# A change to a kernel

A Trainium2 kernel in raw Bass. Each change is traced through the code before it is run; then its result is given, and at the end why.

## The inputs

From the reference program:

~~~python
kernel_name = 'mk_vit_tower_d1_tok_img512_r4_8607b3'
~~~

The reference program's inputs, by name, type and shape:

~~~text
x: float32 [128, 3, 64, 64]
L0_tok_w: float32 [128, 768]
L0_tok_b: float32 [128]
L0_attn_qkv_w: float32 [384, 128]
L0_attn_proj_w: float32 [128, 128]
L0_attn_proj_b: float32 [128]
L0_ffn_router_w: float32 [128, 8]
L0_ffn_router_b: float32 [8]
L0_ffn_Wi: float32 [8, 128, 512]
L0_ffn_Wh: float32 [8, 128, 512]
L0_ffn_b: float32 [8, 512]
L0_ffn_Wo: float32 [8, 128, 128]
L0_ffn_bo: float32 [8, 128]
~~~

## The kernel

This version passes the check below. Parts that the changes do not touch are left out, as marked.

~~~python
from contextlib import ExitStack
import concourse.bass as bass
from concourse import mybir
ALU = mybir.AluOpType
ACT = mybir.ActivationFunctionType
AX_X = mybir.AxisListType.X
F32 = mybir.dt.float32
F16 = mybir.dt.float16
I32 = mybir.dt.int32
P = 128
IMAGES = 128
PATCHES = 16
TOKENS = IMAGES * PATCHES
KCH = 6
HEADS, DH = 8, 16
EXPERTS, TOPK = 8, 2
GATES = 4 * P
ROW_TILES = 4
SUPER = ROW_TILES * P
NSUPER = TOKENS // SUPER
TILES = NSUPER * ROW_TILES
STREAMS = 2
ROUNDS = NSUPER // STREAMS
LN_EPS = 1e-5
RSQRT_GUESS = float(0x5F3759DF)
NEWTON = 3
BIG = 3.0e38
TINY = 2.0 ** -100
W_TOP = 1024.0
EXPONENT = 0x7F800000
TWICE_BIAS = float(254 << 23)
IN_HI, IN_LO, HID_HI, HID_LO = range(4)
SEQ = EXPERTS * TOPK * PATCHES
HALF = SEQ // 2
UNROLL = P // PATCHES
BODIES = IMAGES // UNROLL
C_IDENT = 0
C_BAND = 128
C_OWN = 160
C_RANK = 166
C_COLS = 174
def vit_moe_lstm_kernel(nc, patches, tok_w, tok_b, qkv_w, proj_w, proj_b, router_w, router_b,
                        w_in, w_hid, gate_b, w_out, out_b, consts, out):
    with ExitStack() as ctx:
        def sb(name, shape, dt=F32):
            return ctx.enter_context(nc.sbuf_tensor(name, shape, dt))
        def sem(name):
            return ctx.enter_context(nc.semaphore(name))
        quads = [ctx.enter_context(nc.psum_tensor(f"quad{z}", [P, 4, 512], F32)) for z in range(2)]
        gate_bank = [[quads[0][:, 2 * g + par, :] for par in range(2)] for g in range(2)]
        turned = [quads[1][:, g, :] for g in range(2)]
        yT_bank, y_bank = (quads[1][:, 2 + n, 0:P] for n in range(2))
        cst = sb("cst", [P, C_COLS])
        ident = cst[:, C_IDENT:C_IDENT + P]
        tokw = sb("tokw", [P, KCH, P])
        tokb = sb("tokb", [P, 1])
        qkvw = sb("qkvw", [P, 3, P])
        projw = sb("projw", [P, P])
        projb = sb("projb", [P, P])
        rw_sb = sb("rw_sb", [P, EXPERTS])
        rb_sb = sb("rb_sb", [P, EXPERTS])
        w16 = sb("w16", [P, EXPERTS, 4, GATES], F16)
        stage = sb("stage", [P, 3, GATES])
        big = sb("big", [P, 2, GATES])
        scl = sb("scl", [P, 10])
        unscale8 = sb("unscale8", [P, EXPERTS])
# ... lines 67 to 73 left out
        sizes = {"pt": KCH * SUPER, "hT": SUPER, "h1": SUPER, "xn": SUPER, "xnT": SUPER, "qT": SUPER,
                 "kx": 2 * SUPER, "vt": SUPER, "s_a": SUPER, "s_b": SUPER, "s_e": SUPER, "s_p": SUPER,
                 "axT": 2 * SUPER, "oT": SUPER}
        work = sb("work", [P, sum(sizes.values())])
        B = []
        for flat in (work[:, :], mix[:, :, :].rearrange("p e n -> p (e n)")):
            at, one = 0, {}
            for name, size in sizes.items():
# ... lines 82 to 91 left out
        sti = sb("sti", [P, STREAMS, ROW_TILES], I32)
        bn = sb("bn", [P, STREAMS, ROW_TILES, 6])
        lg = sb("lg", [P, 6, TILES, EXPERTS])
        rt = sb("rt", [P, 8, TILES])
        ck = sb("ck", [P, TILES, 4 * EXPERTS])
        maskT = big[:, :, :].rearrange("p a n -> p (a n)").bitcast(F16)
        xm = sb("xm", [P, 2, 2, SEQ], F16)
        h16 = sb("h16", [P, 2, 2, SEQ], F16)
        hs = sb("hs", [P, 2, SEQ])
        gt = work[:, 0:12 * P].rearrange("p (g n) -> p g n", g=2)
        prod = work[:, 12 * P:16 * P].rearrange("p (g n) -> p g n", g=2)
        thc = sb("thc", [P, 2, P])
        hc = sb("hc", [P, SEQ])
        mst = sb("mst", [P, 2, 2 * SEQ], F16)
        yT = work[:, 24 * P:25 * P]
        cst_s = work[:, 4 * SUPER:4 * SUPER + 4 * SEQ].rearrange("p (h n) -> p h n", h=2)
        scr_c = nc.dram_tensor("scr_c", [IMAGES, 16, PATCHES], F32).ap()
        scr_m = nc.dram_tensor("scr_m", [IMAGES, 16, PATCHES], F16).ap()
        names = """const_in w_small_in w_out_in stage_in stage_free diff_ready top_ready top_done prep_done w_ready
            xT_ready zeroed xm_ready ones_ready passed dve_done tok_w_in routed gap_ready gexp_ready ck_ready yT_psum yT_ready y_psum y_ready y_out""".split()
        S = {n: sem(n) for n in names}
        names = """patches_in patches_first embedded hT_ready h1_tr h1_ready xn_ready xn_tr xnT_ready qkv_ready q_copied v_copied
            kx_ready scores_ready split_ready shifted exp_ready p_ready ax_ready axT_ready heads_ready oT_ready proj_ready h2_ready
            xn2_ready xn2_tr xn2T_ready xT_hi xT_lo router_ready ck_tr ckT_ready
            gates_ready ifg_ready o_ready c_ready tr_ready thc_ready h_ready hid_ready low_ready hc_done mixed m_in c_in prod_ready
            scr_stored""".split()
        pair = {n: [sem(f"{n}{z}") for z in range(2)] for n in names}
        block = ctx.enter_context(nc.Block())
        patches_v = patches.rearrange("(c p) n -> p c n", p=P)
        out_v = out.rearrange("(t p) c -> p t c", p=P)
        @block.sync
        def _(sp):
            def load_patches(z, i):
                tokens = bass.ds((i * STREAMS + z) * SUPER, SUPER)
                for chunks, arrived in ((slice(0, KCH // 2), "patches_first"), (slice(KCH // 2, KCH), "patches_in")):
                    sp.dma_start(B[z]["pt"][:, chunks, :], patches_v[:, chunks, tokens]
                                 ).then_inc(pair[arrived][z], 16)
            sp.dma_start(tokw[:, :, :], tok_w.rearrange("(c p) n -> p c n", p=P)).then_inc(S["tok_w_in"], 16)
            load_patches(0, 0)
            sp.dma_start(tokb[:, :], tok_b).then_inc(S["w_small_in"], 16)
# ... lines 132 to 138 left out
            def load_expert(e):
                for dst, src in ((stage[1:P, 0, :], w_in[bass.ds(e, 1), 1:P, :]),
                                 (stage[0:1, 0, :], gate_b[bass.ds(e, 1), :].unsqueeze(1)),
                                 (stage[:, 1, :], w_hid[bass.ds(e, 1), :, :])):
                    sp.dma_start(dst, src.rearrange("e p n -> (e p) n")).then_inc(S["stage_in"], 16)
                sp.dma_start(stage[1:P, 2, :], w_in[bass.ds(e, 1), 0, :].rearrange("e n -> (e n)")
                             .partition_broadcast(P - 1)).then_inc(S["stage_in"], 16)
# ... lines 146 to 155 left out
            def load_masks(n, half):
                src = scr_m[bass.ds(2 * n, 2), :, :].rearrange("s k b -> (s k b)")
                sp.dma_start(mst[1:P, half, :], src.partition_broadcast(P - 1)).then_inc(pair["m_in"][half], 16)
            def load_weights(n, half):
                src = scr_c[bass.ds(2 * n, 2), :, :].rearrange("s k b -> (s k b)")
                sp.dma_start(cst_s[:, half, :], src.partition_broadcast(P)).then_inc(pair["c_in"][half], 16)
            def store_tile(t, n):
                sp.wait_ge(S["y_ready"], n)
                sp.sem_inc(S["passed"])
                sp.dma_start(out_v[:, bass.ds(t, 1), :], h2[:, bass.ds(t, 1), :]).then_inc(S["y_out"], 16)
            def store_routing(n):
                z, window = n % STREAMS, slice(n * SUPER, (n + 1) * SUPER)
                sp.wait_ge(pair["ckT_ready"][z], n // STREAMS + 1)
                for scr, src in ((scr_m, maskT[16:32, window]), (scr_c, ckT[0:16, window])):
                    sp.dma_start(scr[bass.ds(n * 32, 32), :, :].rearrange("s k b -> k s b"),
                                 src.rearrange("k (s b) -> k s b", b=PATCHES)).then_inc(pair["scr_stored"][z], 16)
# ... lines 172 to 180 left out
            for z in range(STREAMS):
                sp.wait_ge(pair["scr_stored"][z], 32 * ROUNDS)
            def steps(j, first, last):
                for u in range(0, UNROLL, 4):
                    if last and u == UNROLL - 4:
                        break
                    s, n = j * UNROLL + u, j * (UNROLL // 2) + (u // 2 + 2)
                    sp.wait_ge(S["xm_ready"], s + 2)
                    load_masks(n, 0)
                    sp.wait_ge(S["xm_ready"], s + 4)
                    load_masks(n + 1, 1)
                    sp.wait_ge(pair["hc_done"][1], s + 2 + 2)
                    sp.sem_inc(S["passed"])
                    load_weights(n, 0)
                    sp.wait_ge(pair["hc_done"][1], s + 4 + 2)
                    sp.sem_inc(S["passed"])
                    load_weights(n + 1, 1)
                if not first:
                    store_tile(j - 1, j + 1)
# ... lines 200 to 206 left out
        def _(pe):
            def tiles(z, bank):
                return [quads[z][:, bank, t * P:(t + 1) * P] for t in range(ROW_TILES)]
            def turn_rows(z, bank, rows, ready):
                for t in range(ROW_TILES):
                    m = pe.transpose(tiles(z, bank)[t], rows[t], ident)
                m.then_inc(pair[ready][z], 1)
            def embed(z, i):
                for c in range(KCH):
                    if c % (KCH // 2) == 0:
                        pe.wait_ge(pair["patches_in" if c else "patches_first"][z], (i + 1) * 16)
                    m = pe.matmul(quads[z][:, 0, :], tokw[:, c, :], B[z]["pt"][:, c, :],
                                  start=c == 0, stop=c == KCH - 1)
                m.then_inc(pair["embedded"][z], 1)
            def warm_up(z, times):
                for _ in range(times):
                    pe.matmul(quads[z][:, 2, :], tokw[:, 0, :], tokw[:, 1:5, :], start=True, stop=True)
# ... lines 224 to 227 left out
            pe.wait_ge(S["const_in"], 16)
            def attention(i, last):
                for z in range(STREAMS):
                    pe.wait_ge(pair["hT_ready"][z], i + 1)
# ... lines 232 to 244 left out
                for z in range(STREAMS):
# ... lines 246 to 250 left out
                    for t in range(ROW_TILES):
                        for c in range(4):
                            for j in range(4):
                                tok = slice(t * P + 32 * j, t * P + 32 * j + 32)
                                m = pe.matmul(quads[z][32 * j:32 * j + 32, c, t * 64:(t + 1) * 64],
                                              qT[32 * c:32 * c + 32, tok], kx[32 * c:32 * c + 32, :, tok],
                                              start=True, stop=True)
                    m.then_inc(pair["scores_ready"][z], 1)
                if not last:
                    pe.wait_ge(pair["split_ready"][0], i + 1)
                    embed(0, i + 1)
                pe.wait_ge(pair["split_ready"][1], i + 1)
                pe.wait_ge(pair["exp_ready"][0], i * 2 + 2)
                if last:
                    warm_up(1, KCH)
                else:
                    embed(1, i + 1)
                for z in range(STREAMS):
                    vt, axT = B[z]["vt"], B[z]["axT"].rearrange("p (r q) -> p r q", q=32)
                    if not last:
                        pe.wait_ge(pair["hT_ready"][z], i + 2)
                    pe.wait_ge(pair["axT_ready"][z], i + 1)
                    pe.sem_inc(S["passed"])
                    for t in range(ROW_TILES):
                        for j in range(4):
                            for c in range(4):
                                b0 = c * 8 + t * 2
                                m = pe.matmul(quads[z][32 * c:32 * c + 32, j, t * 64:(t + 1) * 64],
                                              vt[32 * j:32 * j + 32, t, 32 * c:32 * c + 32],
                                              axT[32 * j:32 * j + 32, b0:b0 + 2, :], start=True, stop=True)
# ... lines 281 to 290 left out
                for z in range(STREAMS):
                    pe.wait_ge(pair["xn2T_ready"][z], i + 1)
                    for t in range(ROW_TILES):
                        m = pe.matmul(quads[z][:, 2, t * EXPERTS:(t + 1) * EXPERTS],
                                      B[z]["xnT"][:, t * P:(t + 1) * P], rw_sb[:, :], start=True, stop=True)
                    m.then_inc(pair["router_ready"][z], 1)
# ... lines 297 to 300 left out
            for n in range(NSUPER):
                z, bank = n % STREAMS, 2 + n // STREAMS
                for t in range(ROW_TILES):
                    m = pe.transpose(tiles(z, bank)[t][0:4 * EXPERTS, :], ck[:, n * ROW_TILES + t, :], ident)
                m.then_inc(pair["ck_tr"][z], 1)
            def gates(g, par):
                return gate_bank[g][par]
            def from_inputs(g, s, par, passes=range(3)):
                pe.wait_ge(S["xm_ready"], s + 1)
                for n in passes:
                    part, w = ((0, IN_HI), (0, IN_LO), (1, IN_HI))[n]
                    for q in range(4):
                        e = 4 * g + q
                        pe.matmul(gates(g, par)[32 * q:32 * q + 32], xm[:, par, part, 32 * e:32 * e + 32],
                                  w16[:, e, w, :], start=n == 0, stop=False)
            def from_hidden(g, s, par, passes=range(3)):
                for n in passes:
                    part, w = ((0, HID_HI), (0, HID_LO), (1, HID_HI))[n]
                    if n == 0:
                        pe.wait_ge(pair["h_ready"][g], s + 1)
                    if n == 2:
                        pe.wait_ge(pair["low_ready"][g], s + 1)
                    for q in range(4):
                        e = 4 * g + q
                        m = pe.matmul(gates(g, par)[32 * q:32 * q + 32], h16[:, 1 - par, part, 32 * e:32 * e + 32],
                                      w16[:, e, w, :], start=False, stop=n == 2)
                if n == 2:
                    m.then_inc(pair["gates_ready"][g], 1)
            def turn(g, s):
                pe.wait_ge(pair["o_ready"][g], s + 1)
                pe.transpose(turned[g][:, 0:P], gt[:, g, 3 * P:4 * P], ident)
                pe.wait_ge(pair["c_ready"][g], s + 1)
                pe.transpose(turned[g][:, P:2 * P], gt[:, g, 4 * P:5 * P], ident).then_inc(pair["tr_ready"][g], 1)
            pe.wait_ge(S["w_ready"], 1)
            pe.wait_ge(S["zeroed"], 1)
            for z in range(STREAMS):
                pe.wait_ge(pair["ckT_ready"][z], ROUNDS)
            from_inputs(0, 0, 0)
            from_inputs(1, 0, 0)
            from_hidden(0, 0, 0)
            def output(t, operands):
                tokens = bass.ds(t * P, P)
                for n in operands:
                    if n == 0:
                        pe.wait_ge(S["yT_ready"], t + 1)
                        for g in range(2):
                            pe.wait_ge(pair["mixed"][g], t * UNROLL + (UNROLL + 1))
                        pe.matmul(yT_bank, bo2[:, :], ckT[0:2 * EXPERTS, tokens], start=True, stop=False)
                    else:
                        m = pe.matmul(yT_bank, wo[:, n - 1, :], mix[:, n - 1, tokens], start=False, stop=n == EXPERTS)
                if EXPERTS in operands:
                    m.then_inc(S["yT_psum"], 1)
            def turn_output(t):
                pe.wait_ge(S["yT_ready"], t + 2)
                pe.wait_ge(S["y_ready"], t + 1)
                pe.transpose(y_bank, yT, ident).then_inc(S["y_psum"], 1)
            OUTPUT_AT = [(0, 1), (2,), (3,), (4,), (5,), (6,), (7, 8), ()]
            def steps(j, first, last):
                for u in range(UNROLL):
                    s, par = j * UNROLL + u, u % 2
                    end = last and u == UNROLL - 1
                    if not end:
                        from_inputs(0, s + 1, 1 - par, (0,))
                    if not first:
                        output(j - 1, OUTPUT_AT[u])
                        if u == UNROLL - 1:
                            turn_output(j - 1)
                    from_hidden(1, s, par)
                    if not end:
                        from_inputs(0, s + 1, 1 - par, (1, 2))
                    turn(0, s)
                    if not end:
                        from_inputs(1, s + 1, 1 - par)
                        from_hidden(0, s + 1, 1 - par, (0,))
                    turn(1, s)
                    if not end:
                        from_hidden(0, s + 1, 1 - par, (1, 2))
            steps(0, True, False)
            with pe.Fori(1, BODIES - 1) as j:
                steps(j, False, False)
            steps(BODIES - 1, False, True)
            output(BODIES - 1, range(EXPERTS + 1))
            turn_output(BODIES - 1)
        @block.scalar
        def _(act):
            def copy(z, i, after, dst, bank, ready):
                act.wait_ge(pair[after][z], i + 1)
                act.activation(dst, quads[z][:, bank, :], ACT.Copy).then_inc(pair[ready][z], 1)
            def own_head(z, dst, src, n, scale=C_OWN):
                return act.activation(dst, src, ACT.Identity, scale=cst[:, scale + n:scale + n + 1])
            act.wait_ge(S["w_small_in"], 16 * 6)
            act.wait_ge(S["const_in"], 16)
            def embedding(z, i):
                act.wait_ge(pair["embedded"][z], i + 1)
                act.activation(B[z]["hT"], quads[z][:, 0, :], ACT.Identity, bias=tokb[:, 0:1]
                               ).then_inc(pair["hT_ready"][z], 1)
            for z in range(STREAMS):
                embedding(z, 0)
            def attention(i, last):
                for z in range(STREAMS):
                    copy(z, i, "h1_tr", B[z]["h1_f"], 1, "h1_ready")
                for z in range(STREAMS):
                    copy(z, i, "xn_tr", B[z]["xnT"], 2, "xnT_ready")
                for z in range(STREAMS):
                    act.wait_ge(pair["qkv_ready"][z], i + 1)
                    own_head(z, B[z]["kx"][:, 0, :], quads[z][:, 1, :], 0)
                    own_head(z, B[z]["kx"][:, 1, :], quads[z][:, 1, :], 1).then_inc(pair["kx_ready"][z], 1)
                for z in range(STREAMS):
                    act.wait_ge(pair["scores_ready"][z], i + 1)
                    s_all = quads[z][:, :, 0:256].rearrange("p c (r i k) -> p c r i k", i=2, k=PATCHES)
                    for n, dst in enumerate(("s_b", "s_e")):
                        ins = own_head(z, B[z][dst].rearrange("p (c r k) -> p c r k", c=4, k=PATCHES),
                                       s_all[:, :, :, n, :], n + 2)
                    ins.then_inc(pair["split_ready"][z], 1)
                for w in range(2):
                    for z in range(STREAMS):
                        act.wait_ge(pair["shifted"][z], i * 2 + (w + 1))
                        act.activation(B[z]["s_e"], B[z]["s_b"], ACT.Exp).then_inc(pair["exp_ready"][z], 1)
                    if w == 0 and not last:
                        embedding(0, i + 1)
                for z in range(STREAMS):
# ... lines 422 to 426 left out
                    ins.then_inc(pair["ax_ready"][z], 1)
                if not last:
                    embedding(1, i + 1)
                for z in range(STREAMS):
                    act.wait_ge(pair["h2_ready"][z], i + 1)
                    act.activation(h2[:, bass.ds((i * STREAMS + z) * ROW_TILES, ROW_TILES), :], B[z]["h1"], ACT.Copy)
                for z in range(STREAMS):
                    copy(z, i, "xn2_tr", B[z]["xnT"], 1, "xn2T_ready")
                    act.wait_ge(pair["xn2T_ready"][z], i + 1)
                    act.activation(xT[:, 0, bass.ds((i * STREAMS + z) * SUPER, SUPER)], B[z]["xnT"], ACT.Copy
                                   ).then_inc(pair["xT_hi"][z], 1)
            with act.Fori(0, ROUNDS - 1) as i:
                attention(i, False)
            attention(ROUNDS - 1, True)
            act.wait_ge(S["gap_ready"], 1)
            act.activation(rt[:, 7, :], rt[:, 6, :], ACT.Exp).then_inc(S["gexp_ready"], 1)
            for n in range(NSUPER):
                z, bank, window = n % STREAMS, 2 + n // STREAMS, slice(n * SUPER, (n + 1) * SUPER)
                act.wait_ge(pair["ck_tr"][z], n // STREAMS + 1)
                act.activation(maskT[0:32, window], quads[z][0:32, bank, :], ACT.Copy)
                act.activation(ckT[:, window], quads[z][0:32, bank, :], ACT.Copy).then_inc(pair["ckT_ready"][z], 1)
            def gate_tanh(g, s, par, gates, ready):
                if ready == "ifg_ready":
                    act.wait_ge(pair["gates_ready"][g], s + 1)
                act.activation(gt[:, g, gates], gate_bank[g][par][:, gates], ACT.Tanh, scale=unscale[:, g:g + 1]
                               ).then_inc(pair[ready][g], 1)
            def cell_tanh(g, s):
                act.wait_ge(pair["tr_ready"][g], s + 1)
                act.activation(thc[:, g, :], turned[g][:, P:2 * P], ACT.Tanh, scale=0.5
                               ).then_inc(pair["thc_ready"][g], 1)
            IFG, O = slice(0, 3 * P), slice(3 * P, 4 * P)
            act.wait_ge(S["w_ready"], 1)
            gate_tanh(0, 0, 0, IFG, "ifg_ready")
            def copy_output(t):
                act.wait_ge(S["yT_psum"], t + 1)
                act.activation(yT, yT_bank, ACT.Copy).then_inc(S["yT_ready"], 1)
            def steps(j, first, last):
                for u in range(UNROLL):
                    s, par = j * UNROLL + u, u % 2
                    gate_tanh(0, s, par, O, "o_ready")
                    if u == UNROLL - 1 and not first:
                        copy_output(j - 1)
                    gate_tanh(1, s, par, IFG, "ifg_ready")
                    cell_tanh(0, s)
                    gate_tanh(1, s, par, O, "o_ready")
                    cell_tanh(1, s)
                    if not (last and u == UNROLL - 1):
                        gate_tanh(0, s + 1, 1 - par, IFG, "ifg_ready")
            steps(0, True, False)
            with act.Fori(1, BODIES - 1) as j:
                steps(j, False, False)
            steps(BODIES - 1, False, True)
            copy_output(BODIES - 1)
        @block.vector
        def _(dve):
            LINKS = 86
            dve.wait_ge(S["const_in"], 16)
            dve.wait_ge(S["w_small_in"], 16 * 6)
            def weights_top(e):
                dve.wait_ge(S["diff_ready"], e + 1)
                power, minus_inverse, top = (scl[:, n:n + 1] for n in (0, 1, 8))
                chain = (lambda: dve.tensor_reduce(top, stage[:, 0:2, :].rearrange("p a n -> p (a n)"), AX_X, ALU.max,
                                                   apply_absolute_value=True),
                         lambda: dve.tensor_scalar(top, top, TINY, None, ALU.max),
                         lambda: dve.tensor_scalar(power.bitcast(I32), top.bitcast(I32), EXPONENT, None,
                                                   ALU.bitwise_and),
                         lambda: dve.tensor_scalar(top.bitcast(I32), power.bitcast(I32), -1.0, TWICE_BIAS,
                                                   ALU.mult, ALU.add),
                         lambda: dve.tensor_scalar(minus_inverse, top, -1.0, None, ALU.mult))
                for m, op in enumerate(chain):
                    if m < len(chain) - 1:
# ... lines 498 to 501 left out
            TOPS = 4
            def attention(i, last):
                count, before = [0], [None, None]
                def one(z, op, after=None, times=(1, 1), ready=None):
                    if before[z] is not None:
                        done, per_round, n = before[z]
                        dve.wait_ge(done, i * per_round + n)
                    if after is not None:
                        dve.wait_ge(pair[after][z], i * times[0] + times[1])
                    ins = op(z)
                    if ready is not None:
                        before[z] = (pair[ready][z], times[0], times[1])
                        ins.then_inc(pair[ready][z], 1)
# ... lines 515 to 518 left out
                def both(op, after=None, times=(1, 1), ready=None):
                    for z in range(STREAMS):
                        one(z, op, after, times, ready)
                def joint(op, waits=True):
                    if waits:
                        done, per_round, n = before[1]
                        dve.wait_ge(done, i * per_round + n)
                    count[0] += 1
                    before[0] = before[1] = (S["dve_done"], LINKS, count[0])
                    op().then_inc(S["dve_done"], 1)
                def tt(out, a, b, op):
                    return dve.tensor_tensor(out, a, b, op)
                def ts(out, a, s1, s2, op0, op1=None):
                    if op1 is None:
                        return dve.tensor_scalar(out, a, s1, None, op0)
                    return dve.tensor_scalar(out, a, s1, s2, op0, op1)
                def stt(out, a, s1, b, op0, op1):
                    return dve.scalar_tensor_tensor(out=out, in0=a, scalar=s1, in1=b, op0=op0, op1=op1)
                def small(z, n, width=ROW_TILES):
                    return st[:, z, n, 0:width]
                def layernorm(src, after, ready, src_op=None):
                    for z in range(STREAMS):
                        if src_op is not None:
                            one(z, src_op, after, ready="h2_ready")
                            dve.wait_ge(pair["h2_ready"][z], i + 1)
                        elif after is not None:
                            dve.wait_ge(pair[after][z], i + 1)
                        for t in range(ROW_TILES):
# ... lines 547 to 571 left out
                def keys(a):
                    return a.rearrange("p (r k) -> p r k", k=PATCHES)
                def per_row(z, n):
                    return small(z, n, 32).unsqueeze(2).to_broadcast([P, 32, PATCHES])
                def own_col(n):
                    return cst[:, C_OWN + n:C_OWN + n + 1]
# ... lines 578 to 584 left out
                def shift(z, w):
                    band = cst[:, C_BAND + w * PATCHES:C_BAND + (w + 1) * PATCHES] \
                        .unsqueeze(1).to_broadcast([P, 32, PATCHES])
                    one(z, lambda z: tt(keys(B[z]["s_b"]), keys(B[z]["s_a"]), band, ALU.add))
                    one(z, lambda z: dve.tensor_reduce(small(z, 0, 32), keys(B[z]["s_b"]), AX_X, ALU.max))
                    one(z, lambda z: tt(keys(B[z]["s_b"]), keys(B[z]["s_b"]), per_row(z, 0), ALU.subtract),
                        None, (2, w + 1), "shifted")
# ... lines 592 to 608 left out
                def parts(z, j):
                    return (quads[z][:, j, 0:256].rearrange("p (t h q) -> p t h q", t=4, h=2),
                            B[z]["oT"].rearrange("p (t j q) -> p t j q", t=4, j=4)[:, :, j, :])
                for z in range(STREAMS):
                    dve.wait_ge(pair["heads_ready"][z], i + 1)
                    for j in range(4):
                        heads, own = parts(z, j)
                        count[0] += 1
                        ts(own, heads[:, :, 0, :], own_col(4), None, ALU.mult).then_inc(S["dve_done"], 1)
                    for j in range(4):
                        heads, own = parts(z, j)
# ... lines 620 to 629 left out
                both(lambda z: tt(lg[:, LOGITS, bass.ds((i * STREAMS + z) * ROW_TILES, ROW_TILES)],
                                  quads[z][:, 2, 0:32].rearrange("p (t e) -> p t e", e=EXPERTS),
                                  rb_sb[:, :].unsqueeze(1).to_broadcast([P, ROW_TILES, EXPERTS]), ALU.add),
                     "router_ready")
                assert last or count[0] == LINKS, count[0]
            LOGITS, SCORE, FIRST, SECOND, REST, EQUAL = range(6)
            weights_top(0)
# ... lines 637 to 640 left out
            def chain(ins):
                chained[0] += 1
                ins.then_inc(S["routed"], 1)
                dve.wait_ge(S["routed"], chained[0])
            def cols(n):
                return rt[:, n, :].unsqueeze(2).to_broadcast([P, TILES, EXPERTS])
            rank = cst[:, C_RANK:C_RANK + EXPERTS].unsqueeze(1).to_broadcast([P, TILES, EXPERTS])
            dve.wait_ge(S["dve_done"], ROUNDS * LINKS)
            for n, (src, hot) in enumerate(((LOGITS, FIRST), (REST, SECOND))):
                chain(dve.tensor_reduce(rt[:, n, :], lg[:, src], AX_X, ALU.max))
                chain(dve.tensor_tensor(lg[:, EQUAL], lg[:, src], cols(n), ALU.is_equal))
                chain(dve.tensor_tensor(lg[:, SCORE], lg[:, EQUAL], rank, ALU.mult))
                chain(dve.tensor_reduce(rt[:, 2, :], lg[:, SCORE], AX_X, ALU.max))
                chain(dve.tensor_tensor(lg[:, hot], lg[:, SCORE], cols(2), ALU.is_equal))
                if n == 0:
                    chain(dve.scalar_tensor_tensor(out=lg[:, REST], in0=lg[:, FIRST], scalar=-BIG,
                                                   in1=lg[:, LOGITS], op0=ALU.mult, op1=ALU.add))
            dve.tensor_tensor(rt[:, 6, :], rt[:, 1, :], rt[:, 0, :], ALU.subtract).then_inc(S["gap_ready"], 1)
            def choice(k, rows):
                return ck[:, :, rows:rows + 16].rearrange("p t (e k) -> p t e k", k=2)[:, :, :, k]
            for k, hot in enumerate((FIRST, SECOND)):
                chain(dve.tensor_copy(choice(k, 16), lg[:, hot]))
            dve.wait_ge(S["gexp_ready"], 1)
            chain(dve.tensor_scalar(rt[:, 3, :], rt[:, 7, :], 1.0, None, ALU.add))
            chain(dve.reciprocal(rt[:, 4, :], rt[:, 3, :]))
            chain(dve.tensor_tensor(rt[:, 5, :], rt[:, 7, :], rt[:, 4, :], ALU.mult))
            for k, hot in enumerate((FIRST, SECOND)):
                chain(dve.scalar_tensor_tensor(out=choice(k, 0), in0=lg[:, hot], scalar=0.5, in1=cols(4 + k),
                                               op0=ALU.mult, op1=ALU.mult))
            dve.sem_inc(S["ck_ready"])
            for z in range(STREAMS):
                dve.wait_ge(pair["xT_lo"][z], ROUNDS)
            dve.memset(xT[0:1, 0, :], 1.0).then_inc(S["xT_ready"], 1)
            dve.memset(xT[0:1, 1, :], 0.0).then_inc(S["xT_ready"], 1)
            dve.memset(gt[:, :, 4 * P:], 0.0).then_inc(S["zeroed"], 1)
            dve.memset(h16[:, :, 0, 0:HALF], 0.0).then_inc(pair["h_ready"][0], 1)
            dve.memset(h16[:, :, 0, HALF:], 0.0).then_inc(pair["h_ready"][1], 1)
            for g in range(2):
                dve.memset(h16[:, :, 1, g * HALF:(g + 1) * HALF], 0.0).then_inc(pair["low_ready"][g], 1)
            dve.memset(prod[:, 0, 0:P], 0.0).then_inc(S["y_ready"], 1)
            dve.memset(yT, 0.0).then_inc(S["yT_ready"], 1)
# ... lines 682 to 684 left out
            for g in range(2):
                dve.wait_ge(pair["h_ready"][g], 1)
                dve.wait_ge(pair["low_ready"][g], 1)
            def products(g, s):
                dve.wait_ge(pair["ifg_ready"][g], s + 1)
                dve.scalar_tensor_tensor(out=prod[:, g, :].rearrange("p (a u) -> p a u", u=P),
                                         in0=gt[:, g, 0:2 * P].rearrange("p (a u) -> p a u", u=P), scalar=1.0,
                                         in1=gt[:, g, 2 * P:].rearrange("p (a u) -> p a u", a=2)[:, :, 0:P],
                                         op0=ALU.add, op1=ALU.mult).then_inc(pair["prod_ready"][g], 1)
            def cell(g, s):
                dve.wait_ge(pair["prod_ready"][g], s + 1)
                dve.scalar_tensor_tensor(out=gt[:, g, 4 * P:5 * P], in0=prod[:, g, P:], scalar=0.5,
                                         in1=prod[:, g, 0:P], op0=ALU.mult, op1=ALU.add
                                         ).then_inc(pair["c_ready"][g], 1)
            def cols(g):
                return slice(g * HALF, (g + 1) * HALF)
            def hidden_high(g, s, par):
                dve.wait_ge(pair["thc_ready"][g], s + 1)
                dve.scalar_tensor_tensor(out=h16[:, par, 0, cols(g)], in0=turned[g][:, 0:P], scalar=1.0,
                                         in1=thc[:, g, :], op0=ALU.add, op1=ALU.mult
                                         ).then_inc(pair["h_ready"][g], 1)
            def hidden_low(g, s, par):
                dve.wait_ge(pair["hc_done"][g], s + 1)
                dve.scalar_tensor_tensor(out=hs[:, par, cols(g)], in0=turned[g][:, 0:P], scalar=1.0,
                                         in1=thc[:, g, :], op0=ALU.add, op1=ALU.mult
                                         ).then_inc(pair["hid_ready"][g], 1)
                dve.wait_ge(pair["h_ready"][g], s + 2)
                dve.wait_ge(pair["hid_ready"][g], s + 1)
                dve.tensor_tensor(h16[:, par, 1, cols(g)], hs[:, par, cols(g)], h16[:, par, 0, cols(g)],
                                  ALU.subtract).then_inc(pair["low_ready"][g], 1)
            def masked_input(s, par, half, in_half, count):
                dve.wait_ge(pair["m_in"][half], count)
                x_s = xT[:, :, bass.ds(s * PATCHES, PATCHES)].unsqueeze(2).to_broadcast([P, 2, 16, PATCHES])
                m_s = mst[:, half, in_half * SEQ:(in_half + 1) * SEQ].unsqueeze(1).to_broadcast([P, 2, SEQ])
                dve.tensor_tensor(xm[:, par, :, :].rearrange("p a (k b) -> p a k b", b=PATCHES), x_s,
                                   m_s.rearrange("p a (k b) -> p a k b", b=PATCHES), ALU.mult
                                   ).then_inc(S["xm_ready"], 1)
            dve.wait_ge(S["xT_ready"], 2)
            dve.wait_ge(S["ones_ready"], 5)
            masked_input(0, 0, 0, 0, 16)
            masked_input(1, 1, 0, 1, 16)
            products(0, 0)
            cell(0, 0)
            def add_output(t):
                dve.wait_ge(S["y_psum"], t + 1)
                row = h2[:, bass.ds(t, 1), :]
                dve.tensor_tensor(row, y_bank.unsqueeze(1), row, ALU.add).then_inc(S["y_ready"], 1)
            def steps(j, first, last):
                for u in range(UNROLL):
                    s, par = j * UNROLL + u, u % 2
                    if u < UNROLL - 2 or not last:
                        n = u // 2 + 1
                        masked_input(s + 2, par, n % 2, par, j * (16 * UNROLL // 4) + (n // 2 + 1) * 16)
                    products(1, s)
                    hidden_high(0, s, par)
                    cell(1, s)
                    hidden_low(0, s, par)
                    hidden_high(1, s, par)
                    hidden_low(1, s, par)
                    if not (last and u == UNROLL - 1):
                        products(0, s + 1)
                        cell(0, s + 1)
                if not first:
                    add_output(j - 1)
            steps(0, True, False)
            with dve.Fori(1, BODIES - 1) as j:
                steps(j, False, False)
            steps(BODIES - 1, False, True)
            add_output(BODIES - 1)
        @block.gpsimd
        def _(pool):
            for g in range(2):
                pool.memset(hs[:, g, :], 0.0).then_inc(pair["hc_done"][g], 2)
                pool.memset(hc[:, g * HALF:(g + 1) * HALF], 0.0).then_inc(pair["mixed"][g], 1)
            pool.memset(mst[0:1, :, :], 1.0).then_inc(S["ones_ready"], 1)
            pool.memset(scl[:, 7:8], 1.0 / W_TOP).then_inc(S["ones_ready"], 1)
            pool.memset(scl[:, 6:7], -W_TOP).then_inc(S["ones_ready"], 1)
# ... lines 762 to 764 left out
            STEPS = 9
            with pool.Fori(0, EXPERTS) as e:
                count = [0]
                def step(ins):
                    count[0] += 1
                    ins.then_inc(S["prep_done"], 1)
                    pool.wait_ge(S["prep_done"], e * STEPS + count[0])
                    pool.sem_inc(S["passed"])
# ... lines 773 to 780 left out
                step(pool.partition_all_reduce(scl[:, 2:4], scl[:, 0:2], P, bass.bass_isa.ReduceOp.max))
                step(pool.tensor_tensor(unscale8[:, bass.ds(e, 1)], top[2], top[7], ALU.mult))
                step(pool.tensor_tensor(top[5], top[6], top[3], ALU.mult))
                step(pool.tensor_scalar(stage[:, 0, :], stage[:, 0, :], top[5], 0.5, ALU.mult, ALU.mult))
                step(pool.tensor_scalar(stage[:, 1, :], stage[:, 1, :], top[5], 0.25, ALU.mult, ALU.mult))
                cell_gate = stage[:, 0:2, 2 * P:3 * P]
                step(pool.tensor_scalar(cell_gate, cell_gate, 2.0, None, ALU.mult))
                high, low = (w16[:, bass.ds(e, 1), n::2, :].rearrange("p e a n -> p (e a) n") for n in range(2))
                step(pool.tensor_tensor(high, both, zero2, ALU.add))
                step(pool.tensor_tensor(low, both, high, ALU.subtract))
                pool.sem_inc(S["stage_free"])
# ... lines 792 to 795 left out
            pool.wait_ge(S["w_out_in"], 32)
            pool.tensor_scalar(bo2[:, :], bo2[:, :], 2.0, None, ALU.mult).then_inc(S["ones_ready"], 1)
            pool.wait_ge(S["ones_ready"], 5 + EXPERTS + 1)
            pool.memset(scl[:, 0:1], 0.0).then_inc(S["w_ready"], 1)
            def weighted_state(g, s, par, half, in_half, count):
                cols = slice(g * HALF, (g + 1) * HALF)
                if g == 0:
                    pool.wait_ge(pair["c_in"][half], count)
                pool.wait_ge(pair["hid_ready"][g], s + 1)
                pool.wait_ge(pair["mixed"][g], s + 1)
                pool.tensor_tensor(hc[:, cols], hs[:, par, cols],
                                   cst_s[:, half, in_half * SEQ + g * HALF:in_half * SEQ + (g + 1) * HALF],
                                   ALU.mult).then_inc(pair["hc_done"][g], 1)
                pool.wait_ge(pair["hc_done"][g], s + 1 + 2)
                by_choice = hc[:, cols].rearrange("p (e k b) -> p e k b", k=2, b=PATCHES)
                pool.tensor_tensor(mix[:, 4 * g:4 * g + 4, bass.ds(s * PATCHES, PATCHES)], by_choice[:, :, 0, :],
                                   by_choice[:, :, 1, :], ALU.add).then_inc(pair["mixed"][g], 1)
            def steps(j, last):
                for u in range(UNROLL):
                    s, par = j * UNROLL + u, u % 2
                    for g in range(2):
                        weighted_state(g, s, par, u // 2 % 2, par, j * (16 * UNROLL // 4) + (u // 4 + 1) * 16)
            with pool.Fori(0, BODIES - 1) as j:
                steps(j, False)
            steps(BODIES - 1, True)
def kernel(x, L0_tok_w, L0_tok_b, L0_attn_qkv_w, L0_attn_proj_w, L0_attn_proj_b, L0_ffn_router_w,
# ... lines 822 to 833 left out
    for n, scale in enumerate((DH ** -0.5, 1.0, 0.5)):
# ... lines 835 to 858 left out
    for name, arr in laid:
        arr = _np.ascontiguousarray(arr)
        arrays[f"in_{name}_dram"] = arr
        args.append(nc.dram_tensor(f"in_{name}_dram", arr.shape, _mybir.dt.from_np(arr.dtype),
                                   kind="ExternalInput").ap())
    args.append(nc.dram_tensor("out_dram", (TOKENS, P), _mybir.dt.float32, kind="ExternalOutput").ap())
# ... lines 865 to 868 left out
~~~

## The check

Each version is built for the chip and then run in the instruction-level simulator with its race detector on. The run must end, and the outputs must be finite and agree with the reference within bounds. A version can fail by a data race, a semaphore race, a deadlock, NaN or inf, wrong values, a read of memory that it has not written, or a refusal by the build. The simulator fills memory that was never written with NaN and refuses most reads of bytes that still belong to an earlier tile. The race detector takes semaphore waits and drains, with what follows from them, as order. Queue order serves between TensorE's matmuls and transposes, except in the row-tile case below; on another engine it does not order a compute instruction's write after an earlier compute instruction's read, whatever the distance. It also counts as data races, when nothing orders them, two engines on one PSUM bank and 32-partition quadrant, reads included; two matmuls from different row tiles of one tiling mode into one bank and quadrant; and two Pool instructions in which different Q7 cores both read or both write the same 16 partitions, the cores being counted from each operand's start partition. A wait on an engine's compute instruction covers its earlier compute instructions. Most reads of SBUF or PSUM bytes last written under another tensor's name are refused, padding included.

## Change 1, to the kernel above

~~~diff
--- before.py
+++ after.py
@@ -48,7 +48,7 @@
             return ctx.enter_context(nc.semaphore(name))
         quads = [ctx.enter_context(nc.psum_tensor(f"quad{z}", [P, 4, 512], F32)) for z in range(2)]
         gate_bank = [[quads[0][:, 2 * g + par, :] for par in range(2)] for g in range(2)]
-        turned = [quads[1][:, g, :] for g in range(2)]
+        turned = [quads[1][:, g, 0:P] for g in range(2)]
         yT_bank, y_bank = (quads[1][:, 2 + n, 0:P] for n in range(2))
         cst = sb("cst", [P, C_COLS])
         ident = cst[:, C_IDENT:C_IDENT + P]
@@ -104,6 +104,7 @@
         hc = sb("hc", [P, SEQ])
         mst = sb("mst", [P, 2, 2 * SEQ], F16)
         yT = work[:, 24 * P:25 * P]
+        state = work[:, 25 * P:27 * P].rearrange("p (g n) -> p g n", g=2)
         cst_s = work[:, 4 * SUPER:4 * SUPER + 4 * SEQ].rearrange("p (h n) -> p h n", h=2)
         scr_c = nc.dram_tensor("scr_c", [IMAGES, 16, PATCHES], F32).ap()
         scr_m = nc.dram_tensor("scr_m", [IMAGES, 16, PATCHES], F16).ap()
@@ -113,7 +114,7 @@
         names = """patches_in patches_first embedded hT_ready h1_tr h1_ready xn_ready xn_tr xnT_ready qkv_ready q_copied v_copied
             kx_ready scores_ready split_ready shifted exp_ready p_ready ax_ready axT_ready heads_ready oT_ready proj_ready h2_ready
             xn2_ready xn2_tr xn2T_ready xT_hi xT_lo router_ready ck_tr ckT_ready
-            gates_ready ifg_ready o_ready c_ready tr_ready thc_ready h_ready hid_ready low_ready hc_done mixed m_in c_in prod_ready
+            gates_ready ifg_ready o_ready c_ready thc_ready state_ready tr_ready h_ready hid_ready low_ready hc_done mixed m_in c_in prod_ready
             scr_stored""".split()
         pair = {n: [sem(f"{n}{z}") for z in range(2)] for n in names}
         block = ctx.enter_context(nc.Block())
@@ -327,10 +328,8 @@
                 if n == 2:
                     m.then_inc(pair["gates_ready"][g], 1)
             def turn(g, s):
-                pe.wait_ge(pair["o_ready"][g], s + 1)
-                pe.transpose(turned[g][:, 0:P], gt[:, g, 3 * P:4 * P], ident)
-                pe.wait_ge(pair["c_ready"][g], s + 1)
-                pe.transpose(turned[g][:, P:2 * P], gt[:, g, 4 * P:5 * P], ident).then_inc(pair["tr_ready"][g], 1)
+                pe.wait_ge(pair["state_ready"][g], s + 1)
+                pe.transpose(turned[g], state[:, g, :], ident).then_inc(pair["tr_ready"][g], 1)
             pe.wait_ge(S["w_ready"], 1)
             pe.wait_ge(S["zeroed"], 1)
             for z in range(STREAMS):
@@ -354,27 +353,30 @@
                 pe.wait_ge(S["yT_ready"], t + 2)
                 pe.wait_ge(S["y_ready"], t + 1)
                 pe.transpose(y_bank, yT, ident).then_inc(S["y_psum"], 1)
-            OUTPUT_AT = [(0, 1), (2,), (3,), (4,), (5,), (6,), (7, 8), ()]
+            OUTPUT_AT = [(), (0, 1), (2,), (3,), (4,), (5,), (6, 7, 8), ()]
             def steps(j, first, last):
                 for u in range(UNROLL):
                     s, par = j * UNROLL + u, u % 2
                     end = last and u == UNROLL - 1
                     if not end:
                         from_inputs(0, s + 1, 1 - par, (0,))
+                    if u or not first:
+                        turn(1, s - 1)
                     if not first:
                         output(j - 1, OUTPUT_AT[u])
                         if u == UNROLL - 1:
                             turn_output(j - 1)
+                    if not end:
+                        from_inputs(0, s + 1, 1 - par, (1, 2))
                     from_hidden(1, s, par)
                     if not end:
-                        from_inputs(0, s + 1, 1 - par, (1, 2))
+                        from_inputs(1, s + 1, 1 - par, (0,))
                     turn(0, s)
                     if not end:
-                        from_inputs(1, s + 1, 1 - par)
-                        from_hidden(0, s + 1, 1 - par, (0,))
-                    turn(1, s)
-                    if not end:
-                        from_hidden(0, s + 1, 1 - par, (1, 2))
+                        from_inputs(1, s + 1, 1 - par, (1, 2))
+                        from_hidden(0, s + 1, 1 - par)
+                if last:
+                    turn(1, IMAGES - 1)
             steps(0, True, False)
             with pe.Fori(1, BODIES - 1) as j:
                 steps(j, False, False)
@@ -451,9 +453,17 @@
                 act.activation(gt[:, g, gates], gate_bank[g][par][:, gates], ACT.Tanh, scale=unscale[:, g:g + 1]
                                ).then_inc(pair[ready][g], 1)
             def cell_tanh(g, s):
+                act.wait_ge(pair["c_ready"][g], s + 1)
+                act.activation(thc[:, g, :], gt[:, g, 4 * P:5 * P], ACT.Tanh, scale=0.5
+                               ).then_inc(pair["thc_ready"][g], 1)
+            def state_high(g, s, par):
                 act.wait_ge(pair["tr_ready"][g], s + 1)
-                act.activation(thc[:, g, :], turned[g][:, P:2 * P], ACT.Tanh, scale=0.5
-                               ).then_inc(pair["thc_ready"][g], 1)
+                act.activation(h16[:, par, 0, g * HALF:(g + 1) * HALF], turned[g], ACT.Copy
+                               ).then_inc(pair["h_ready"][g], 1)
+            def state_whole(g, s, par):
+                act.wait_ge(pair["hc_done"][g], s + 1)
+                act.activation(hs[:, par, g * HALF:(g + 1) * HALF], turned[g], ACT.Copy
+                               ).then_inc(pair["hid_ready"][g], 1)
             IFG, O = slice(0, 3 * P), slice(3 * P, 4 * P)
             act.wait_ge(S["w_ready"], 1)
             gate_tanh(0, 0, 0, IFG, "ifg_ready")
@@ -463,15 +473,24 @@
             def steps(j, first, last):
                 for u in range(UNROLL):
                     s, par = j * UNROLL + u, u % 2
+                    if u or not first:
+                        state_high(1, s - 1, 1 - par)
+                    if u or not first:
+                        state_whole(1, s - 1, 1 - par)
                     gate_tanh(0, s, par, O, "o_ready")
                     if u == UNROLL - 1 and not first:
                         copy_output(j - 1)
+                    cell_tanh(0, s)
                     gate_tanh(1, s, par, IFG, "ifg_ready")
-                    cell_tanh(0, s)
+                    state_high(0, s, par)
+                    state_whole(0, s, par)
                     gate_tanh(1, s, par, O, "o_ready")
                     cell_tanh(1, s)
                     if not (last and u == UNROLL - 1):
                         gate_tanh(0, s + 1, 1 - par, IFG, "ifg_ready")
+                if last:
+                    state_high(1, IMAGES - 1, 1)
+                    state_whole(1, IMAGES - 1, 1)
             steps(0, True, False)
             with act.Fori(1, BODIES - 1) as j:
                 steps(j, False, False)
@@ -698,16 +717,13 @@
                                          ).then_inc(pair["c_ready"][g], 1)
             def cols(g):
                 return slice(g * HALF, (g + 1) * HALF)
-            def hidden_high(g, s, par):
+            def new_state(g, s):
+                dve.wait_ge(pair["o_ready"][g], s + 1)
                 dve.wait_ge(pair["thc_ready"][g], s + 1)
-                dve.scalar_tensor_tensor(out=h16[:, par, 0, cols(g)], in0=turned[g][:, 0:P], scalar=1.0,
+                dve.scalar_tensor_tensor(out=state[:, g, :], in0=gt[:, g, 3 * P:4 * P], scalar=1.0,
                                          in1=thc[:, g, :], op0=ALU.add, op1=ALU.mult
-                                         ).then_inc(pair["h_ready"][g], 1)
-            def hidden_low(g, s, par):
-                dve.wait_ge(pair["hc_done"][g], s + 1)
-                dve.scalar_tensor_tensor(out=hs[:, par, cols(g)], in0=turned[g][:, 0:P], scalar=1.0,
-                                         in1=thc[:, g, :], op0=ALU.add, op1=ALU.mult
-                                         ).then_inc(pair["hid_ready"][g], 1)
+                                         ).then_inc(pair["state_ready"][g], 1)
+            def state_low(g, s, par):
                 dve.wait_ge(pair["h_ready"][g], s + 2)
                 dve.wait_ge(pair["hid_ready"][g], s + 1)
                 dve.tensor_tensor(h16[:, par, 1, cols(g)], hs[:, par, cols(g)], h16[:, par, 0, cols(g)],
@@ -723,8 +739,6 @@
             dve.wait_ge(S["ones_ready"], 5)
             masked_input(0, 0, 0, 0, 16)
             masked_input(1, 1, 0, 1, 16)
-            products(0, 0)
-            cell(0, 0)
             def add_output(t):
                 dve.wait_ge(S["y_psum"], t + 1)
                 row = h2[:, bass.ds(t, 1), :]
@@ -732,18 +746,20 @@
             def steps(j, first, last):
                 for u in range(UNROLL):
                     s, par = j * UNROLL + u, u % 2
+                    products(0, s)
+                    if u or not first:
+                        state_low(1, s - 1, 1 - par)
+                    cell(0, s)
                     if u < UNROLL - 2 or not last:
                         n = u // 2 + 1
                         masked_input(s + 2, par, n % 2, par, j * (16 * UNROLL // 4) + (n // 2 + 1) * 16)
+                    new_state(0, s)
                     products(1, s)
-                    hidden_high(0, s, par)
+                    state_low(0, s, par)
                     cell(1, s)
-                    hidden_low(0, s, par)
-                    hidden_high(1, s, par)
-                    hidden_low(1, s, par)
-                    if not (last and u == UNROLL - 1):
-                        products(0, s + 1)
-                        cell(0, s + 1)
+                    new_state(1, s)
+                if last:
+                    state_low(1, IMAGES - 1, 1)
                 if not first:
                     add_output(j - 1)
             steps(0, True, False)
~~~

### Trace

1. The hunks, in order.
- `turned[g]` narrows from the whole bank to `quads[1][:, g, 0:P]`.
- New `state = work[:, 25 * P:27 * P]`, fp32 columns 3200 to 3455.
- New semaphore pair `state_ready`.
- PE `turn`: two transposes (of gate o and of the cell) become one, of `state`; its waits on `o_ready` and `c_ready` become one on `state_ready`.
- `OUTPUT_AT` shifts by one step; PE `steps` delays `turn(1, ·)` into the next step and reorders the passes; a tail `turn(1, IMAGES - 1)` is added.
- ACT: `cell_tanh` reads `gt[4P:5P]`; new `state_high` writes `h16` and `state_whole` writes `hs`; new step order and tail.
- DVE: `hidden_high/low` become `new_state` and `state_low`; `products(0)` and `cell(0)` move to the step's top; tail `state_low`.

2. Does `state` overlap live bytes? `gt` is 0:1536, `prod` 1536:2048, `cst_s` 2048:3072, `yT` 3072:3200, so 3200:3456 is clear of them. In `sizes`, `pt` takes 3072 columns, so these bytes lie in stream 0's `hT`, whose attention use is over: `new_state` runs behind the DVE's whole routing phase. The tensor name is still `work`. `new_state(g, 0)` writes all 128 columns before PE reads them behind `state_ready` 1. Semaphores: 26 + 2·49 = 124, under the 256 on the core, of which some are reserved.

3. Is the arithmetic the same? Before: transpose(o) + 1, times tanh(transpose(c)/2). Now: (o + 1)·tanh(c/2), transposed once. Elementwise work commutes with a transpose. `h16` gets the fp16 copy, `hs` the fp32 copy, and `state_low` subtracts them as before. Operands are legal: ACT reads PSUM and SBUF and writes SBUF; `new_state` has two SBUF inputs both starting at partition 0, so the quadrant hazard stated by the Trainium skill, "VectorE: DVE Perf Modes", does not arise.

4. Buffer `state[g]`: can `new_state(g, s+1)` overwrite it under the transpose of step s? DVE runs `state_low(g, s)` first, with `wait_ge(h_ready, s + 2)`; that increment is `state_high(g, s)`, which waited for `tr_ready` s+1. Closed for both g.

5. `turned[g]`, banks 0 and 1 of `quads[1]`: can PE write while ACT reads? `turn(g, s+1)` waits for `state_ready` s+2. DVE before that passed `state_low(g, s)`, which waits for `hid_ready` s+1, the later of ACT's two reads (`state_whole`). For g = 1 this `state_low(1, s)` sits near the top of step s+1, before `new_state(1, s+1)`. DVE no longer touches these banks. The rule on simultaneous access to one bank and quadrant ("PSUM — Partial Sum Buffer" in the Trainium skill) is met.

6. Gate banks: PE lost its wait on `o_ready`; does `from_inputs(0, s+1, 1-par, (0,))` now start while ACT still reads bank [0][1-par] for step s-1? Earlier on PE, `turn(0, s-1)` waits for `state_ready[0]` s, and `new_state(0, s-1)` waits for `o_ready[0]` s. Closed. For g = 1, `turn(1, s-1)` in step s precedes `from_inputs(1, s+1, …)` and carries `o_ready[1]` s the same way. For s = 0 the waits on `ckT_ready` ROUNDS cover the first use.

7. `gt` columns.
- O: `gate_tanh(0, s+1, O)` follows `state_high(1, s)`, hence `new_state(1, s)` and the earlier `new_state(0, s)`. `gate_tanh(1, s+1, O)` follows `state_high(0, s+1)`, hence `new_state(0, s+1)`, after `new_state(1, s)`.
- IFG: `gate_tanh(0, s+1, IFG)` follows `cell_tanh(1, s)`, hence `cell(1, s)`, after `products(0, s)`. `gate_tanh(1, s+1, IFG)` follows `cell_tanh(0, s+1)`, hence `cell(0, s+1)`, after `products(1, s)`.
- Cell: `cell(g, s+1)` overwrites what `cell_tanh(g, s)` reads; DVE passed `new_state(g, s)`, which waits for `thc_ready` s+1.
- DVE to DVE: `products(g, s+1)` reads the cell from `cell(g, s)`. Its wait on `ifg_ready` reaches `cell_tanh(g, s)` on ACT, which waited for `c_ready` s+1. That also orders the reuse of `prod`.
- `thc`: `cell_tanh(g, s+1)` waits for `c_ready` s+2, behind `new_state(g, s)`.

8. `h16`: `state_high(g, s+1)` writes the slot that `from_hidden(g, s)` reads; `tr_ready` s+2 follows `from_hidden(g, s)` on PE. `state_low(g, s)` writes the low part behind the same chain. Its previous DVE reader, `state_low(g, s-2)`, precedes `new_state(g, s)`.
`h_ready` now has two incrementing engines: the DVE memset, then ACT. Could ACT's increment meet the wait for 1? ACT's first comes after `turn(g, 0)`, which follows `from_hidden(g, 0)`'s wait and DVE's own `wait_ge(pair["h_ready"][g], 1)`. Ordered.

9. `hs`: `state_whole(g, s)` waits for `hc_done` s+1. The memset gives 2, so s+1 means Pool finished step s-2, the last user of that slot. DVE's read in `state_low(g, s-2)` precedes `new_state(g, s)`, which ACT has already covered through `tr_ready`. The Pool memset of `hs[:, 1, :]` carries `hc_done[1]`; ACT waits for it in `state_whole(1, 0)` before `state_whole(0, 1)` writes slot 1.

10. `xm`: `masked_input(s+2, par)` overwrites what `from_inputs(0 and 1, s)` read in PE step s-1. DVE has passed `products(0, s)`; `ifg_ready[0]` s+1 needs `gates_ready[0]` s+1, raised by `from_hidden(0, s)`, now after `from_inputs(1, s, …, (1, 2))`. Closed, for s = 0 as well: both `from_inputs` precede `from_hidden(0, 0, 0)`.

11. Deadlock, middle step s. ACT begins with `state_high(1, s-1)`, needing PE `turn(1, s-1)`; PE needs only `xm_ready` s+2 and `new_state(1, s-1)`, both from DVE step s-1. DVE runs `products(0, s)`, `state_low(1, s-1)`, `cell(0, s)`; ACT `cell_tanh(0, s)` follows. PE `from_hidden(1, s)` has its `h_ready` and `low_ready`, so ACT's IFG for g = 1 runs. `new_state(0, s)` releases `turn(0, s)`, then `state_high/whole(0, s)`, `state_low(0, s)`, `from_hidden(0, s+1)`, and ACT's last IFG. No cycle.
At s = 0 the guards `u or not first` skip step -1. At s = 127 PE's tail `turn(1, 127)` feeds ACT's tail and then DVE's tail `state_low`.

12. Outputs: at u = 1 of body j, `output(j-1, (0, 1))` waits for `mixed` 8j+1, so Pool step 8j-1, which needs `state_whole(1, 8j-1)`: ACT's first action in step 8j, fed by `turn(1, 8j-1)` at PE u = 0. With the old slot u = 0 the same turn also comes first. Operand 8 is at u = 6; `copy_output` at ACT u = 7 waits for it, and `turn_output` at PE u = 7 follows `turn(1, s-1)`, so ACT can reach the copy. All nine operands appear once, in order.
SP's slowest wait, `hc_done[1]` ≥ 8j+10, needs Pool step 8j+7, hence PE step 8j+8, whose `xm_ready` 8j+10 uses masks `n = 4j+4`, loaded just earlier at u = 4. No cycle. At the end `mixed` 129, `yT_ready` 16 and 17, and `y_ready` 16 are all reached.

13. Weighing: no fault was met. The riskiest access is PE's early write into a gate bank after its direct `o_ready` wait went; it is closed by `dve.wait_ge(pair["o_ready"][g], s + 1)` in `new_state` through `state_ready`. Left-out lines 682–684 belong to the unchanged start. The forecast is a pass.

Verdict before the run: it passes the check (chance of passing: 88 in 100).

### Result

The version passed the check.

## Why change 1 passed

A near version failed with a data race:

~~~text
PsumBankConflict: PSUM bank conflict (core 0): DVE READ(quad1) and the earlier Activation READ(quad1) both use PSUM bank 4, partitions 0-31, and nothing orders them: the earlier instruction is Activation instruction #72 and engine DVE is only synchronized with Activation instructions through #70.
Prior Instruction I-2708 : ACT Activation wait:S[hc_done0]>=1 out=[dt.float32@hs_set:[[512, 128], [1, 128]]] in=[dt.float32@quad1_set:[[2048, 128], [1, 128]], 0, 1, 0] func=ActivationFunctionType.Copy  update:S[hid_ready0]++1
[cut]
~~~

From that version to this one:

~~~diff
--- before.py
+++ after.py
@@ -476,7 +476,7 @@
                     if u or not first:
                         state_high(1, s - 1, 1 - par)
-                    gate_tanh(0, s, par, O, "o_ready")
                     if u or not first:
                         state_whole(1, s - 1, 1 - par)
+                    gate_tanh(0, s, par, O, "o_ready")
                     if u == UNROLL - 1 and not first:
                         copy_output(j - 1)
@@ -484,6 +484,6 @@
                     gate_tanh(1, s, par, IFG, "ifg_ready")
                     state_high(0, s, par)
+                    state_whole(0, s, par)
                     gate_tanh(1, s, par, O, "o_ready")
-                    state_whole(0, s, par)
                     cell_tanh(1, s)
                     if not (last and u == UNROLL - 1):
@@ -726,5 +726,6 @@
             def state_low(g, s, par):
                 dve.wait_ge(pair["h_ready"][g], s + 2)
-                dve.tensor_tensor(h16[:, par, 1, cols(g)], turned[g], h16[:, par, 0, cols(g)],
+                dve.wait_ge(pair["hid_ready"][g], s + 1)
+                dve.tensor_tensor(h16[:, par, 1, cols(g)], hs[:, par, cols(g)], h16[:, par, 0, cols(g)],
                                   ALU.subtract).then_inc(pair["low_ready"][g], 1)
             def masked_input(s, par, half, in_half, count):
~~~

The tightest place is PSUM bank `turned[g]`, which ACT now reads twice, in `state_high` and again in `state_whole`. In the passing version no DVE instruction of the recurrence reads it. `new_state` takes `gt` and `thc` from SBUF, and `state_low` subtracts from `hs[:, par, cols(g)]` behind `dve.wait_ge(pair["hid_ready"][g], s + 1)`. That wait also keeps the next `turn` off the bank: `new_state(g, s+1)` follows it on DVE and releases PE through `state_ready`.

The near version shows what these lines prevent. Its `state_low` read `turned[g]` behind `h_ready` alone, so DVE was ordered after `state_high` but not after the later `state_whole`. The message names the ACT side: `hc_done0`>=1, output `hs_set`, update `hid_ready0`, which is `state_whole(0, 0)`. The DVE side is likely `state_low(0, 0)`. "Only synchronized … through #70" likely marks `state_high`, with `gate_tanh` between it and #72.

The rule is in the check's text and the message: two engines on one bank and quadrant conflict, reads included. The Trainium skill's "PSUM — Partial Sum Buffer" measures the same for ScalarE and VectorE reads. The near version on a chip: not run.

Moving `state_whole` next to `state_high` would not by itself have ordered the DVE read; the `hs` operand and its wait do.

The trace in hindsight. The forecast was right. Step 5 decided it: it took `state_whole` as the later ACT read, tied it to `hid_ready`, and noted that DVE no longer touches these banks.

Step 2 is false in "26 + 2·49 = 124": the lists hold 26 single names and 48 pairs, so 122. Step 12 is false in "ACT's first action in step 8j": `state_high(1, s - 1, 1 - par)` comes first and `state_whole` second. Neither changes the finding.

Step 2's claim that stream 0's `hT` is finished rests partly on attention lines left out; the pass supports it in the simulator. The pass likewise settles there the deadlock traces of steps 11 and 12 and the `o_ready` chain of step 6.

To carry over. When a change makes one engine read a PSUM bank twice, check that any other engine touching that bank waits for the second read, or takes its operand from the SBUF copy behind that copy's semaphore; read against read conflicts too.
